# A change to a kernel

A Trainium2 kernel in Tile. Each change is traced through the code before it is run; then its result is given, and at the end why.

## The inputs

The reference program's inputs, by name, type and shape:

~~~text
x: float32 [32, 112, 256]
ctx_1024: float32 [32, 375, 256]
L0_attn_W_qkv: float32 [256, 768]
L0_attn_W_out: float32 [256, 256]
L0_xattn_Wq: float32 [256, 256]
L0_xattn_Wkv: float32 [256, 512]
L0_xattn_Wo: float32 [256, 256]
L0_xattn_rel_bias: float32 [32, 16]
L0_ffn_router_w: float32 [8, 256]
L0_ffn_gate_w: float32 [8, 256, 512]
L0_ffn_gate_b: float32 [8, 512]
L0_ffn_up_w: float32 [8, 256, 512]
L0_ffn_up_b: float32 [8, 512]
L0_ffn_down_w: float32 [8, 512, 256]
L0_ffn_down_b: float32 [8, 256]
~~~

## The kernel

This version passes the check below. Parts that the changes do not touch are left out, as marked.

~~~python
from contextlib import ExitStack
from functools import partial
import numpy as np
import concourse.bass as bass
import concourse.tile as tile
from concourse import mybir
from concourse.masks import make_identity
from concourse._compat import with_exitstack
F32 = mybir.dt.float32
I32 = mybir.dt.int32
AF = mybir.ActivationFunctionType
ALU = mybir.AluOpType
AX = mybir.AxisListType
PSUM = bass.MemoryType.PSUM
DRAM = bass.MemoryType.DRAM
B, S, D = 32, 112, 256
H, DH = 16, 16
K = 375
WINDOW = 64
NBUCKET = 32
E, FF = 8, 512
P = 128
GB = 4
NG = B // GB
GT = GB * S
KC = 125
NKC = K // KC
NC2 = D // P
NFC = FF // P
NREL = S + K - 1
# ... lines 31 to 36 stand in the diff
NPAIR = 14
NHALF = 15
NT = NPAIR + NHALF
NB = 2 * NPAIR + NHALF
TOK = B * S
ROW = D + 1 + E
NONE = E * CAP
IN_ORDER = {mybir.EngineType.PE, mybir.EngineType.DVE, mybir.EngineType.Activation}
FILLS = 28
WROW = NC2 * FF * 2 + NFC * D + 2 * NFC
def _bucket(rel):
    n = abs(rel)
    starts = (12, 16, 23, 32, 46, 64, 91)
    b = n if n < 8 else 8 + sum(n >= s for s in starts)
    return b + (16 if rel > 0 else 0)
def _one_hot_buckets():
    t = np.zeros((NBUCKET, NREL), np.float32)
    for j in range(NREL):
        t[_bucket(K - 1 - j), j] = 1.0
    return t
def _head_parity():
    odd = (np.arange(P) // DH) % 2
# ... lines 59 to 66 left out
    w_out: bass.AP,
    wq: bass.AP,
    wkv: bass.AP,
    wo: bass.AP,
    rel_bias: bass.AP,
    router_t: bass.AP,
    expert_w: bass.AP,
    down_b: bass.AP,
    one_hot: bass.AP,
    parity: bass.AP,
    out: bass.AP,
):
    nc = tc.nc
# ... lines 80 to 89 stand in the diff
    make_identity(nc, ident)
    par = const.tile([P, 2], F32, name="par")
    nc.sync.dma_start(par, parity)
    loose = {}
    def pool_order():
        traced = nc.cur_bb.bb.instructions
        mark, before_these, these, group = traced[-1], [], [], None
        def queue():
            nonlocal mark, before_these, these, group
            k = len(traced)
            while traced[k - 1] is not mark:
                k -= 1
            mark = traced[-1]
            for ins in traced[k:]:
                if ins.engine != mybir.EngineType.Pool:
                    continue
                own = loose.get(ins.name)
                if own is None or own != group:
                    before_these, these, group = these or before_these, [], own
                these.append(ins)
                for other in before_these:
                    tc.add_manual_dep(
                        ins, other.name,
# ... lines 113 to 118 left out
    keep = ctx.enter_context(tc.tile_pool(name="keep", bufs=1))
    small = ctx.enter_context(tc.tile_pool(name="small", bufs=3))
    dram = ctx.enter_context(tc.tile_pool(name="dram", bufs=1, space=DRAM))
    ps_sc = ctx.enter_context(tc.tile_pool(name="ps_sc", bufs=4, space=PSUM))
    ps_tr = ctx.enter_context(tc.tile_pool(name="ps_tr", bufs=2, space=PSUM))
    ps_pj = ctx.enter_context(tc.tile_pool(name="ps_pj", bufs=2, space=PSUM))
    def whole(name, shape, pattern, base=0, channel=0):
        i = keep.tile(shape, I32, tag="whole", name=f"{name}_i")
        nc.gpsimd.iota(i, pattern=pattern, base=base, channel_multiplier=channel)
        f = keep.tile(shape, F32, name=name)
        nc.gpsimd.tensor_copy(f, i)
        return f
    def over(v, shape, axis):
        return v.unsqueeze(axis).to_broadcast(shape)
    def row_of(ap):
        return bass.IndirectOffsetOnAxis(ap=ap, axis=0)
    with ExitStack() as att, ExitStack() as own_att:
        wpool = att.enter_context(tc.tile_pool(name="wpool", bufs=1))
        one = att.enter_context(tc.tile_pool(name="one", bufs=1))
        two = att.enter_context(tc.tile_pool(name="two", bufs=2))
        selfp = own_att.enter_context(tc.tile_pool(name="selfp", bufs=1, side="right"))
        def weight(name, ap, n, pool=wpool):
            t = pool.tile([P, NC2, n], F32, tag=name, name=name)
            nc.sync.dma_start(t, ap.rearrange("(c p) n -> p c n", p=P))
            return t
        w_qkv_sb = weight("w_qkv_sb", w_qkv, 3 * D, selfp)
        w_out_sb = weight("w_out_sb", w_out, D, selfp)
        hot = two.tile([NBUCKET, NREL], F32, tag="ct", name="hot")
        nc.sync.dma_start(hot, one_hot)
        rb = wpool.tile([NBUCKET, H], F32, name="rb")
        nc.sync.dma_start(rb, rel_bias)
        wq_sb = weight("wq_sb", wq, D)
        wkv_sb = weight("wkv_sb", wkv, 2 * D)
        wo_sb = weight("wo_sb", wo, D)
# ... lines 153 to 159 stand in the diff
        wmask = selfp.tile([S, S], F32, name="wmask")
        nc.gpsimd.memset(wmask, 0.0)
        nc.gpsimd.affine_select(
            out=wmask, in_=wmask, compare_op=ALU.is_ge, fill=MASKED,
            base=0, pattern=[[-1, S]], channel_multiplier=1,
        )
        nc.gpsimd.affine_select(
            out=wmask, in_=wmask, compare_op=ALU.is_gt, fill=MASKED,
            base=WINDOW, pattern=[[1, S]], channel_multiplier=-1,
        )
        before = keep.tile([S, E, E], F32, name="before")
        nc.gpsimd.memset(before, 1.0)
        nc.gpsimd.affine_select(
            out=before, in_=before, compare_op=ALU.is_gt, fill=0.0,
            base=0, pattern=[[1, E], [-1, E]], channel_multiplier=0,
        )
        earlier = keep.tile([S, S], F32, name="earlier")
        nc.gpsimd.memset(earlier, 1.0)
        nc.gpsimd.affine_select(
            out=earlier, in_=earlier, compare_op=ALU.is_gt, fill=0.0,
            base=0, pattern=[[1, S]], channel_multiplier=-1,
        )
        ones = keep.tile([S, P], F32, name="ones")
# ... lines 183 to 185 left out
        zeros = wpool.tile([P, ROW], F32, name="zeros")
        nc.gpsimd.memset(zeros, 0.0)
        nc.sync.dma_start(xslots[NONE:NONE + 1, :], zeros[0:1, :])
        for h in range(2):
            nc.sync.dma_start(out[TOK + h * P:TOK + (h + 1) * P, :], zeros[:, :D])
        number = whole("number", [S, B], [[S, B]], channel=1)
        vps = ps_pj.tile([P, 512], F32, tag="pj", name="vps")
        nc.tensor.matmul(vps[:H, :NREL], rb, hot, start=True, stop=True)
        by_rel = two.tile([H, NREL], F32, tag="ct", name="by_rel")
        nc.vector.tensor_copy(by_rel, vps[:H, :NREL])
        by_rel_d = dram.tile([H, NREL], F32, name="by_rel_d")
        nc.sync.dma_start(by_rel_d, by_rel)
        bias = wpool.tile([S, H, K], F32, name="bias")
        nc.sync.dma_start(
            bias,
            bass.AP(
                tensor=by_rel_d.tensor, offset=by_rel_d.offset,
                ap=[[1, S], [NREL, H], [1, K]],
            ),
        )
        all_sent, scored = [], {}
        def follow(ins, others, reason):
            for other in others:
                tc.add_manual_dep(
                    ins, other.name,
                    mybir.DependencyInfo(mybir.DependencyClass.Sync, mybir.DependencyReason.DATA),
                    reason=reason,
                )
        def padded(name, rows, n, pool=wpool):
            t = pool.tile([rows, n, H, 2 * DH], F32, name=name)
            nc.gpsimd.memset(t, 0.0)
            nc.gpsimd.memset(t[:, :, :, DH:DH + 1], 1.0)
            return t
        v_self = padded("v_self", S, GB, selfp)
        v_cross = [padded(f"v_cross{i}", KC, NKC) for i in range(2)]
        normed, self_in, cross_q, keys, turned, avs = {}, {}, {}, {}, {}, {}
        def norm(g, n):
            xg = xs[g]
            st = small.tile([S, GB, nc.vector.BN_STATS_DIM], F32, tag="st", name=f"st{g}_{n}")
# ... lines 225 to 231 stand in the diff
            nc.gpsimd.tensor_scalar(rstd, mv[:, :, 1], EPS, None, op0=ALU.add)
            nc.gpsimd.tensor_tensor(rstd, rstd, neghalf, op=ALU.pow)
            nc.gpsimd.tensor_tensor(shift, mv[:, :, 0], rstd, op=ALU.mult)
            nc.gpsimd.tensor_scalar(shift, shift, -1.0, None, op0=ALU.mult)
            normed[g, n] = xn, rstd, shift
        def scale(g, n, b2):
            xn, rstd, shift = normed[g, n][:3]
            for b in (2 * b2, 2 * b2 + 1):
                nc.scalar.activation(
                    xn[:, b, :D], xs[g][:, b, :], AF.Identity,
                    bias=shift[:, b:b + 1], scale=rstd[:, b:b + 1],
                )
            if b2 == 1:
                normed[g, n] = [xn]
        def norm_t(g, n, c):
            if c == 0:
                normed[g, n].append(keep.tile([P, NC2, GT], F32, tag="xnT", name=f"xnT{g}_{n}"))
            xn, xnT = normed[g, n]
            tp = ps_pj.tile([P, GB, S], F32, tag="pj", name=f"tp{g}_{n}_{c}")
            for b in range(GB):
                nc.tensor.transpose(tp[:, b, :], xn[:, b, c * P:(c + 1) * P], ident[:S, :S])
            nc.scalar.copy(xnT[:, c, :], tp.rearrange("p b s -> p (b s)"))
        def project(ps, w, xT):
            for k in range(NC2):
                nc.tensor.matmul(ps, w[:, k, :], xT[:, k, :], start=(k == 0), stop=(k == NC2 - 1))
        def by_parity(dst, ps):
# ... lines 258 to 275 stand in the diff
            xnT = normed[g, 1][1]
            ps = ps_pj.tile([S, 2, D], F32, tag="pj", name=f"vps{g}_{b2}")
            for i in range(2):
                b = 2 * b2 + i
                for k in range(NC2):
                    nc.tensor.matmul(
                        ps[:, i, :], xnT[:, k, b * S:(b + 1) * S], w_qkv_sb[:, k, 2 * D:3 * D],
                        start=(k == 0), stop=(k == NC2 - 1),
                    )
            nc.scalar.copy(
                v_self[:, 2 * b2:2 * b2 + 2, :, 0:DH],
                ps.rearrange("q i (h d) -> q i h d", d=DH),
            )
        def cross_queries(g, c):
            if c == 0:
                cross_q[g] = two.tile([P, NC2, 2, GT], F32, tag="q_cross", name=f"q_cross{g}")
            ps = ps_pj.tile([P, GT], F32, tag="pj", name=f"q2ps{g}_{c}")
            project(ps, wq_sb[:, :, c * P:(c + 1) * P], normed[g, 2][1])
            by_parity(cross_q[g][:, c], ps)
        def load_context(g, b):
            ct = two.tile([P, NC2, K], F32, tag="ct", name=f"ct{g}_{b}")
            nc.sync.dma_start(ct, ctx_t[g * GB + b].rearrange("(c p) k -> p c k", p=P))
            keys[g, b] = [ct]
        def cross_k(g, b, c):
            if c == 0:
                keys[g, b].append(two.tile([P, NC2, K], F32, tag="kT", name=f"kT{g}_{b}"))
            ct, kT = keys[g, b]
            ps = ps_pj.tile([P, K], F32, tag="pj", name=f"k2ps{g}_{b}_{c}")
            project(ps, wkv_sb[:, :, c * P:(c + 1) * P], ct)
            nc.scalar.copy(kT[:, c, :], ps)
        def cross_v(g, b, js):
            ct = keys[g, b][0]
            ps = ps_pj.tile([KC, len(js), D], F32, tag="pj", name=f"v2ps{g}_{b}_{js[0]}")
            for i, j in enumerate(js):
                for k in range(NC2):
                    nc.tensor.matmul(
                        ps[:, i, :], ct[:, k, j * KC:(j + 1) * KC], wkv_sb[:, k, D:2 * D],
                        start=(k == 0), stop=(k == NC2 - 1),
                    )
            nc.scalar.copy(
# ... lines 316 to 445 stand in the diff
        def choose(g):
            xnT = normed[g, 3][1]
            lg = ps_pj.tile([S, GB, E], F32, tag="pj", name=f"lg{g}")
            for b in range(GB):
                for k in range(2):
                    nc.tensor.matmul(
                        lg[:, b, :], xnT[:, k, b * S:(b + 1) * S], rw_sb[:, k, :],
                        start=(k == 0), stop=(k == NC2 - 1),
                    )
            top = small.tile([S, GB], F32, tag="top", name=f"top{g}")
            pr = small.tile([S, GB, E], F32, tag="pr", name=f"pr{g}")
            nc.vector.tensor_reduce(top, lg, AX.X, ALU.max)
            nc.vector.tensor_tensor(
                pr, lg, top.unsqueeze(2).to_broadcast([S, GB, E]), op=ALU.subtract
            )
            nc.scalar.activation(pr, pr, AF.Exp)
            probs[g] = [pr]
        def rank(g):
            pr = probs[g][0]
            tot = small.tile([S, GB], F32, tag="tot", name=f"tot{g}")
            nc.vector.tensor_reduce(tot, pr, AX.X, ALU.add)
            nc.vector.reciprocal(tot, tot)
            nc.gpsimd.tensor_tensor(
                pr, pr, tot.unsqueeze(2).to_broadcast([S, GB, E]), op=ALU.mult
            )
            mine = pr.unsqueeze(3).to_broadcast(four)
            other = pr.unsqueeze(2).to_broadcast(four)
            gt = small.tile(four, F32, tag="gt", name=f"gt{g}", bufs=1)
            eq = small.tile(four, F32, tag="eq", name=f"eq{g}", bufs=1)
# ... lines 475 to 477 left out
        def front(g):
            pr, gt, eq = probs[g]
            nc.gpsimd.tensor_tensor(
                eq, eq, before.unsqueeze(1).to_broadcast(four), op=ALU.mult
            )
            nc.gpsimd.tensor_tensor(gt, gt, eq, op=ALU.add)
        def gate(g):
            pr, gt, _ = probs.pop(g)
            rank = small.tile([S, GB, E], F32, tag="rank", name=f"rank{g}")
            nc.vector.tensor_reduce(rank, gt, AX.X, ALU.add)
            picks = small.tile([S, 2, GB, E], F32, tag="picks", name=f"picks{g}")
            nc.vector.tensor_scalar(picks[:, 0], rank, 0.5, None, op0=ALU.is_lt)
            nc.vector.tensor_scalar(picks[:, 1], rank, 1.5, None, op0=ALU.is_lt)
            nc.gpsimd.tensor_tensor(pr, pr, picks[:, 1], op=ALU.mult)
            picked[g] = picks
            gates_of[g] = pr
        def weight_gates(g):
            pr = gates_of[g]
            tot2 = small.tile([S, GB], F32, tag="tot", name=f"tot2{g}")
            nc.vector.tensor_reduce(tot2, pr, AX.X, ALU.add)
            nc.vector.tensor_scalar(tot2, tot2, 1e-9, None, op0=ALU.add)
            nc.vector.reciprocal(tot2, tot2)
            xn = normed[g, 3][0]
            gates = xn[:, :, D + 1:]
            nc.gpsimd.tensor_tensor(
                gates, pr, tot2.unsqueeze(2).to_broadcast([S, GB, E]), op=ALU.mult
            )
            nc.gpsimd.tensor_copy(xn[:, :, D], number[:, g * GB:(g + 1) * GB])
            gates_of[g] = gates
        rows_of = {}
        def count(g):
            count = ps_pj.tile([P, 2, GB * E], F32, tag="pj", name=f"count{g}")
# ... lines 510 to 512 left out
            row = small.tile([S, GB, E], F32, tag="row", name=f"row{g}")
            for b in range(GB):
                cols = slice(b * E, (b + 1) * E)
                nc.vector.tensor_tensor(
                    row[:, b, :], count[:S, 0, cols], taken[:S], op=ALU.add
                )
                nc.vector.tensor_tensor(taken, taken, count[:, 1, cols], op=ALU.add)
            rows_of[g] = row
        def address(g):
            row, picks = rows_of[g], picked.pop(g)
            part = small.tile([S, 2, GB, E], F32, tag="part", name=f"part{g}")
            at = small.tile([S, 2, GB], F32, tag="at", name=f"at{g}")
            for k in range(2):
                nc.gpsimd.tensor_tensor(part[:, k], row, picks[:, k], op=ALU.mult)
            nc.gpsimd.tensor_tensor(part[:, 1], part[:, 1], part[:, 0], op=ALU.subtract)
            nc.vector.tensor_reduce(at, part, AX.X, ALU.add)
            to = small.tile([S, 2, GB], I32, tag="to", name=f"to{g}")
            nc.vector.tensor_copy(to, at)
            rows_of[g] = to
        def send(g, b):
            to, xn = rows_of[g], normed[g, 3][0]
            for k in range(2):
                sent = nc.gpsimd.indirect_dma_start(
                    out=xslots, out_offset=bass.IndirectOffsetOnAxis(
                        ap=to[:, k, b:b + 1], axis=0),
                    in_=xn[:, b, :], in_offset=None,
                )
                tc.declare_no_dep(sent.ins, group="sent", reason="rows differ")
                tc.add_to_no_dep_group("sent", sent.ins)
                all_sent.append(sent.ins)
                loose[sent.ins.name] = "sent"
        def blank(i, after):
            n = NONE // FILLS
            part = xslots[i * n:(i + 1) * n, :].rearrange("(p n) d -> p n d", p=P)
# ... lines 547 to 549 left out
        def turn_gates(g):
            gates = gates_of.pop(g)
            tp = ps_pj.tile([E, GB, S], F32, tag="pj", name=f"gtp{g}")
# ... lines 553 to 557 left out
        def down_bias(g):
            gT = turned_gates.pop(g)
            for b2 in range(GB // 2):
                ps = ps_pj.tile([S, 2, D], F32, tag="pj", name=f"dbps{g}_{b2}")
# ... lines 562 to 565 left out
                half = xs[g][:, 2 * b2:2 * b2 + 2, :]
# ... lines 567 to 589 left out
        nc.gpsimd.affine_select(
            out=upto, in_=upto, compare_op=ALU.is_ge, fill=0.0,
            base=0, pattern=[[1, E], [-1, E]], channel_multiplier=0,
        )
        plans = {}
        def tmp(name, shape, **kw):
            return keep.tile(shape, F32, tag=name, name=f"{name}{len(plans)}", **kw)
# ... lines 597 to 603 left out
        def lay_out(which, npair, nhalf, start, have, pairs_of, blocks_of):
            kinds = [(0, npair, slice(0, npair), 2)]
# ... lines 606 to 633 left out
            own, past = tmp("own", [P, nt, E], bufs=2), tmp("past", [P, nt, E])
# ... lines 635 to 652 left out
            weigh_i = keep.tile([P, nt], I32, tag="weigh", name=f"weigh{which}", bufs=2)
# ... lines 654 to 658 left out
            for name in ("shift", "rest"):
                part = tmp("part_of", [P, nt, E])
# ... lines 661 to 669 left out
            there, rows = tmp("there", [P, nb]), tmp("rows", [P, nb])
            for out_, op, v in ((there, ALU.is_lt, "rest"), (rows, ALU.add, "shift")):
                for k, n, tiles_at, m in kinds:
                    at = slice(k * 2 * npair, k * 2 * npair + n * m)
# ... lines 674 to 686 left out
            for k, n, tiles_at, m in kinds:
                at = slice(k * 2 * npair, k * 2 * npair + n * m)
# ... lines 689 to 716 left out
        def fetch(k):
            which, i, first, n = order[k]
# ... lines 719 to 726 left out
            xg = pool_of["early" if early else "work"].tile(
                [P, 2, ROW], F32, tag="xg", name=f"xg{k}", bufs=2 if early else 5
            )
            for h in range(n):
                got = nc.gpsimd.indirect_dma_start(
                    out=xg[:, h, :], out_offset=None, in_=xslots,
                    in_offset=row_of(rows_i[:, first + h:first + h + 1]),
                )
                follow(got.ins, all_sent[:2 * B * EARLY // NG] if which == 0 else all_sent, "rows")
            fetched[k] = w, xg
        def target(k):
            which, i, first, n = order[k]
            aside, own = plans[which][2:4]
# ... lines 740 to 743 left out
            nc.vector.tensor_tensor(
                to[:, :n], xg[:, :n, D], aside[:, first:first + n], op=ALU.add
            )
            nc.vector.tensor_tensor(
                gates[:, :n], xg[:, :n, D + 1:], over(own[:, i], [P, n, E], 1), op=ALU.mult
            )
            nc.vector.tensor_reduce(gate[:, :n], gates[:, :n], AX.X, ALU.add)
            return to, gate
        def turned_in(k):
            n, xg = order[k][3], fetched[k][1]
            tp = ps_tr.tile([P, NC2, 2 * P], F32, tag="tr", name=f"xtp{k}")
            for c in range(NC2):
                for h in range(n):
                    nc.tensor.transpose(
                        tp[:, c, h * P:(h + 1) * P], xg[:, h, c * P:(c + 1) * P], ident
                    )
            xT = pool_of["work"].tile([P, NC2, 2 * P], F32, tag="xT", name=f"xT{k}")
            nc.vector.tensor_copy(xT[:, :, :n * P], tp[:, :, :n * P])
            return xT
        def hidden(k, xT, hid, f):
            st, w = order[k][3] * P, fetched[k][0]
            bias_at = 2 * NC2 * FF + NFC * D
            ps = ps_sc.tile([P, 2, 2 * P], F32, tag="sc", name=f"gu{k}_{f}")
            for m in range(2):
                for c in range(NC2):
                    lo = (m * NC2 + c) * FF + f * P
                    nc.tensor.matmul(
                        ps[:, m, :st], w[:, lo:lo + P], xT[:, c, :st],
                        start=(c == 0), stop=(c == NC2 - 1),
                    )
            sil = pool_of["work"].tile([P, 2 * P], F32, tag="sil", name=f"sil{k}_{f}")
            nc.scalar.activation(
                sil[:, :st], ps[:, 0, :st], AF.Silu, bias=w[:, bias_at + f:bias_at + f + 1]
            )
            nc.vector.scalar_tensor_tensor(
                hid[:, f, :st], ps[:, 1, :st], w[:, bias_at + NFC + f:bias_at + NFC + f + 1],
                sil[:, :st], op0=ALU.add, op1=ALU.mult,
            )
        def down(k, hid, to, gate):
            n, w = order[k][3], fetched.pop(k)[0]
            py = ps_pj.tile([P, 2, D], F32, tag="pj", name=f"py{k}")
            for h in range(n):
                for f in range(NFC):
                    lo = 2 * NC2 * FF + f * D
                    nc.tensor.matmul(
                        py[:, h, :], hid[:, f, h * P:(h + 1) * P], w[:, lo:lo + D],
                        start=(f == 0), stop=(f == NFC - 1),
                    )
            y = pool_of["work"].tile([P, 2, D], F32, tag="y", name=f"y{k}")
            for h in range(n):
                nc.scalar.mul(y[:, h, :], py[:, h, :], gate[:, h:h + 1])
                added = nc.gpsimd.indirect_dma_start(
                    out=out, out_offset=row_of(to[:, h:h + 1]), in_=y[:, h, :], in_offset=None,
                    compute_op=ALU.add,
                )
                loose[added.ins.name] = k
                if h == 1:
                    tc.declare_no_dep(added.ins, last.ins, reason="tokens of one expert differ")
                last = added
        def experts():
            fetch(2)
            xT, pending = turned_in(0), None
            for k in range(len(order)):
# ... lines 807 to 811 left out
                    if f == 1:
                        yield
                to, gate = target(k)
                yield
                if k + 1 < len(order):
                    xT = turned_in(k + 1)
                if pending is not None:
                    down(*pending)
                pending = (k, hid, to, gate)
                if k == len(order) - 2:
                    down(*pending)
                    pending = None
            down(*pending)
# ... lines 825 to 887 stand in the diff
        batches = [(g, b) for g in range(NG) for b in range(GB)]
        for i, gb in enumerate(batches):
            prior = [slot_of["c", *batches[i - 1], s] for s in range(4)] if i else [15, 16, 17, 18]
            put(slot_of["c", *batches[i - 2], 1] if i > 1 else 0, load_context, *gb)
            put(prior[1], cross_k, *gb, 0)
# ... lines 893 to 917 stand in the diff
                part()
                queue_pool()
            planning, tiles = iter(()), iter(())
            for slot in range(min(steps), max(steps) + 1):
                if slot == free_self:
                    own_att.close()
                    pool_of["early"] = ctx.enter_context(
                        tc.tile_pool(name="early", side="right", reuse_waits="tile")
                    )
                if slot == free_all:
                    att.close()
                    for name, bufs in (("wts", 5), ("work", 3)):
                        pool_of[name] = ctx.enter_context(
                            tc.tile_pool(name=name, bufs=bufs, reuse_waits="tile")
                        )
# ... lines 933 to 947 stand in the diff
                for fn in steps.get(slot, []):
                    do(fn)
                    if rest:
                        do(rest.pop(0))
                for part in rest:
                    do(part)
                next(planning, None)
                next(tiles, None)
                queue_pool()
            for _ in planning:
                next(tiles, None)
                queue_pool()
            for _ in tiles:
                queue_pool()
            queue_pool()
def kernel(**inputs):
    import concourse.bacc as _bacc
    from concourse.bass_utils import run_bass_kernel_spmd as _run
    a = {k: np.asarray(v) for k, v in inputs.items()}
    def rows(w):
        n = w.shape[-1]
        return w.reshape(E, -1, P, n).transpose(0, 2, 1, 3).reshape(E * P, -1)
    def by_slot(w):
        return w.reshape(NC2, 4, 2, DH, D).transpose(0, 2, 1, 3, 4).reshape(D, D)
    expert_w = np.concatenate([
        rows(a["L0_ffn_gate_w"]), rows(a["L0_ffn_up_w"]), rows(a["L0_ffn_down_w"]),
        rows(a["L0_ffn_gate_b"][..., None]), rows(a["L0_ffn_up_b"][..., None]),
# ... lines 975 to 991 left out
    arrays, args = {}, []
    for name, v in feeds:
        v = np.ascontiguousarray(v)
        arrays[f"in_{name}_dram"] = v
        args.append(
            nc.dram_tensor(
                f"in_{name}_dram", v.shape, mybir.dt.from_np(v.dtype), kind="ExternalInput"
            ).ap()
        )
    args.append(nc.dram_tensor("out_0_dram", (TOK + 2 * P, D), F32, kind="ExternalOutput").ap())
    with tile.TileContext(nc) as tc:
        decoder_kernel(tc, *args)
    r = _run(nc, [arrays], core_ids=[0])
    return r.results[0]["out_0_dram"][:TOK].reshape(B, S, D)
~~~

## The check

Each version is built for the chip and then run in the instruction-level simulator with its race detector on. The run must end, and the outputs must be finite and agree with the reference within bounds. A version can fail by a data race, a semaphore race, a deadlock, NaN or inf, wrong values, a read of memory that it has not written, or a refusal by the build. The simulator fills memory that was never written with NaN and refuses most reads of bytes that still belong to an earlier tile. Tile gives a tile its slot at its first write; tiles of one tag take their slots in the order in which the code first writes them, while other ready work may be reordered; a deadlock over slots is found when the kernel is built.

## Change 1, to the kernel above

~~~diff
--- before.py
+++ after.py
@@ -31,6 +31,8 @@
 MASKED = -1.0e30
 FAR = 3.0e38
 EPS = 1e-5
+NX = 5
+LAG = 4
 CAP = B * S
 EARLY = 6
 NFIRST = 10
@@ -80,10 +82,11 @@
     const = ctx.enter_context(tc.tile_pool(name="const", bufs=1))
     resid = ctx.enter_context(tc.tile_pool(name="resid", bufs=1))
     slots = ctx.enter_context(tc.tile_pool(name="slots", bufs=1, space=DRAM))
-    xs = [resid.tile([S, GB, D], F32, tag=f"x{g}", name=f"x{g}") for g in range(NG)]
+    xs = {}
     taken = resid.tile([P, E], F32, name="taken")
     xslots = slots.tile([NONE + 1, ROW], F32, name="xslots")
     def load_x(g):
+        xs[g] = resid.tile([S, GB, D], F32, tag="x", name=f"x{g}", bufs=NX)
         nc.sync.dma_start(xs[g], x[g * GB:(g + 1) * GB].rearrange("b s d -> s b d"))
     load_x(0)
     ident = const.tile([P, P], F32, name="ident")
@@ -153,7 +156,7 @@
         rw_sb = weight("rw_sb", router_t, E, keep)
         db_sb = keep.tile([E, D], F32, name="db_sb")
         nc.sync.dma_start(db_sb, down_b)
-        for g in range(1, NG):
+        for g in range(1, NX):
             load_x(g)
         neghalf = keep.tile([S, GB], F32, name="neghalf")
         nc.gpsimd.memset(neghalf, -0.5)
@@ -225,7 +228,8 @@
             mv = small.tile([S, GB, nc.vector.BN_AGGR_DIM], F32, tag="mv", name=f"mv{g}_{n}")
             rstd = small.tile([S, GB], F32, tag="rstd", name=f"rstd{g}_{n}")
             shift = small.tile([S, GB], F32, tag="shift", name=f"shift{g}_{n}")
-            xn = keep.tile([S, GB, ROW], F32, tag="xn", name=f"xn{g}_{n}", bufs=2)
+            tag, width = ("xr", ROW) if n == 3 else ("xn", D)
+            xn = keep.tile([S, GB, width], F32, tag=tag, name=f"xn{g}_{n}")
             for b in range(GB):
                 nc.vector.bn_stats(out=st[:, b, :], in_=xg[:, b, :])
                 nc.vector.bn_aggr(out=mv[:, b, :], in_=st[:, b, :])
@@ -258,18 +262,17 @@
             for p in range(2):
                 nc.scalar.mul(dst[:, p, :], ps, par[:, p:p + 1])
         def self_q(g, c):
-            if c == 0:
-                self_in[g] = (
-                    selfp.tile([P, NC2, GT], F32, tag="q_self", name=f"q_self{g}"),
-                    selfp.tile([P, NC2, 2, GT], F32, tag="k_self", name=f"k_self{g}"),
-                )
+            q = selfp.tile([P, GT], F32, tag=f"q_self{c}", name=f"q_self{g}_{c}")
             ps = ps_pj.tile([P, GT], F32, tag="pj", name=f"qps{g}_{c}")
             project(ps, w_qkv_sb[:, :, c * P:(c + 1) * P], normed[g, 1][1])
-            nc.scalar.mul(self_in[g][0][:, c, :], ps, DH ** -0.5)
+            nc.scalar.mul(q, ps, DH ** -0.5)
+            self_in[g, c] = [q]
         def self_k(g, c):
+            k = selfp.tile([P, 2, GT], F32, tag=f"k_self{c}", name=f"k_self{g}_{c}")
             ps = ps_pj.tile([P, GT], F32, tag="pj", name=f"kps{g}_{c}")
             project(ps, w_qkv_sb[:, :, D + c * P:D + (c + 1) * P], normed[g, 1][1])
-            by_parity(self_in[g][1][:, c], ps)
+            by_parity(k, ps)
+            self_in[g, c].append(k)
         def heads(v):
             return v.rearrange("q (h d) -> q h d", d=DH)
         def self_v(g, b2):
@@ -316,130 +319,142 @@
                 v_cross[b % 2][:, js[0]:js[-1] + 1, :, 0:DH],
                 ps.rearrange("q i (h d) -> q i h d", d=DH),
             )
-        def weights_of(kind, g, b, s):
-            return two.tile([S, 4, K], F32, tag="w", name=f"{kind}w{g}_{b}_{s}", bufs=3)
-        def turned_of(kind, g, b, s):
-            return two.tile([KC, NKC, 4, S], F32, tag="wT", name=f"{kind}wT{g}_{b}_{s}", bufs=3)
-        def self_score(g, b, c):
-            qT, kM = self_in[g]
-            at_b = slice(b * S, (b + 1) * S)
-            sc = [
-                ps_sc.tile([S, 2, S], F32, tag="sc", name=f"ssc{g}_{b}_{c}_{r}") for r in range(4)
-            ]
+        def scores(cross, selfs):
+            name = "_".join(str(v) for part in (cross or (), *selfs) for v in part)
+            w = two.tile([S, 4, K + S], F32, tag="w", name=f"w{name}", bufs=3)
+            low = small.tile([S, 3, 4], F32, tag="low", name=f"low{name}")
+            at = K if cross else 0
+            sc = [ps_sc.tile([S, 512], F32, tag="sc", name=f"sc{name}_{r}") for r in range(4)]
+            if cross:
+                g, b, s = cross
+                c, p = divmod(s, 2)
+                kT, q = keys[g, b][1], cross_q[g]
+                for r in range(4):
+                    rows = slice(32 * r, 32 * r + 32)
+                    scored[cross] = nc.tensor.matmul(
+                        sc[r][:, :K], q[rows, c, p, b * S:(b + 1) * S], kT[rows, c, :],
+                        start=True, stop=True,
+                    ).ins
+            if selfs:
+                g, b, s = selfs[0]
+                c, p = divmod(s, 2)
+                n, at_b = len(selfs), slice(b * S, (b + 1) * S)
+                q, k = self_in[g, c]
+                for r in range(4):
+                    rows = slice(32 * r, 32 * r + 32)
+                    nc.tensor.matmul(
+                        sc[r][:, at:at + n * S].rearrange("q (p k) -> q p k", p=n),
+                        q[rows, at_b], k[rows, p:p + n, at_b], start=True, stop=True,
+                    )
+            spans = []
+            if cross:
+                spans.append((0, K))
+            spans += [(at + i * S, at + (i + 1) * S) for i in range(len(selfs))]
             for r in range(4):
-                rows = slice(32 * r, 32 * r + 32)
-                nc.tensor.matmul(
-                    sc[r], qT[rows, c, at_b], kM[rows, c, :, at_b], start=True, stop=True
-                )
-            w = weights_of("s", g, b, c)
-            w = w[:, :, 0:2 * S].rearrange("q r (p k) -> q r p k", p=2)
-            top = small.tile([S, 4, 2], F32, tag="top_self", name=f"stop{g}_{b}_{c}")
+                for i, (lo, hi) in enumerate(spans):
+                    if cross and i == 0:
+                        c, p = divmod(cross[2], 2)
+                        add = bias[:, 8 * c + 2 * r + p, :]
+                    else:
+                        add = wmask
+                    nc.vector.tensor_tensor_reduce(
+                        out=w[:, r, lo:hi], in0=sc[r][:, lo:hi], in1=add,
+                        scale=-1.0, scalar=FAR, op0=ALU.add, op1=ALU.min,
+                        accum_out=low[:, i, r:r + 1],
+                    )
+            for i, (lo, hi) in enumerate(spans):
+                nc.gpsimd.tensor_tensor(
+                    w[:, :, lo:hi], w[:, :, lo:hi],
+                    low[:, i].unsqueeze(2).to_broadcast([S, 4, hi - lo]), op=ALU.subtract,
+                )
+            return w
+        def weigh(cross, selfs, j, w):
+            n = NKC if cross else 0
+            if j == 0:
+                name = "_".join(str(v) for part in (cross or (), *selfs) for v in part)
+                wT = two.tile([KC, NKC + 1, 4, S], F32, tag="wT", name=f"wT{name}", bufs=3)
+                if cross:
+                    turned["c", *cross] = wT, 0
+                for i, part in enumerate(selfs):
+                    turned["s", *part] = wT, n + i
+            wT, _ = turned[("c", *cross) if cross else ("s", *selfs[0])]
+            lo, m = (j * KC, KC) if j < n else (n * KC + (j - n) * S, S)
+            kind = "c" if j < n else "s"
+            tp = ps_tr.tile([KC, 4, S], F32, tag="tr", name=f"{kind}tr{wT.name}_{j}")
             for r in range(4):
+                nc.tensor.transpose(tp[:m, r, :], w[:, r, lo:lo + m], ident[:S, :S])
+            nc.scalar.activation(wT[:m, j], tp[:m], AF.Exp, scale=-1.0)
+        def average(half, cross, own):
+            sides = [("c", cross)] * bool(cross) + [("s", own)] * bool(own)
+            av = ps_pj.tile(
+                [P, len(sides), 2, S], F32, tag="pj",
+                name="av" + "_".join(f"{k}{g}_{b}_{half}" for k, (g, b) in sides),
+            )
+            if half == 0:
+                out_t = one.tile(
+                    [P, len(sides), 4, S], F32, tag="out_t",
+                    name="out_t" + "_".join(f"{k}{g}_{b}" for k, (g, b) in sides),
+                )
+                avs[cross, own] = out_t
+            for i, (k, (g, b)) in enumerate(sides):
+                for p in range(2):
+                    wT, first = turned.pop((k, g, b, 2 * half + p))
+                    n = NKC if k == "c" else 1
+                    for j in range(n):
+                        for r in range(4):
+                            h = 8 * half + 2 * r + p
+                            if k == "c":
+                                v, x = v_cross[b % 2][:, j, h, :], wT[:, j, r, :]
+                            else:
+                                v, x = v_self[:, b, h, :], wT[:S, first, r, :]
+                            nc.tensor.matmul(
+                                av[32 * r:32 * r + 32, i, p, :], v, x,
+                                start=(j == 0), stop=(j == n - 1),
+                            )
+            nc.scalar.copy(avs[cross, own][:, :, 2 * half:2 * half + 2, :], av)
+        def divide(cross, own):
+            out_t = avs[cross, own]
+            n = out_t.shape[1]
+            o = one.tile([S, n, H, DH], F32, tag="o", name=f"o{out_t.name}")
+            for i in range(n):
+                tq = ps_pj.tile([S, 4, 4, 2 * DH], F32, tag="pj", name=f"tq{out_t.name}_{i}")
+                for s in range(4):
+                    nc.tensor.transpose(
+                        tq[:, s].rearrange("q r d -> q (r d)"), out_t[:, i, s, :], ident
+                    )
+                tq = tq.rearrange("q s r d -> q (s r) d")
+                tot = small.tile([S, H], F32, tag="tot_av", name=f"tot{out_t.name}_{i}")
+                nc.vector.reciprocal(tot, tq[:, :, DH])
                 nc.vector.tensor_tensor(
-                    w[:, r], sc[r], wmask.unsqueeze(1).to_broadcast([S, 2, S]), op=ALU.add
-                )
-            nc.vector.tensor_reduce(top, w, AX.X, ALU.max)
-            nc.gpsimd.tensor_tensor(
-                w, w, top.unsqueeze(3).to_broadcast([S, 4, 2, S]), op=ALU.subtract
-            )
-            return w
-        def self_weigh(g, b, c, p, w):
-            if p == 0:
-                turned["s", g, b, c] = turned_of("s", g, b, c)
-            tp = ps_tr.tile([S, 4, S], F32, tag="tr", name=f"str{g}_{b}_{c}_{p}")
-            for r in range(4):
-                nc.tensor.transpose(tp[:, r, :], w[:, r, p, :], ident[:S, :S])
-            nc.scalar.activation(turned["s", g, b, c][:S, p], tp, AF.Exp)
-        def self_average(g, b, c):
-            wT = turned.pop(("s", g, b, c))
-            if c == 0:
-                avs[g, 1, b] = selfp.tile(
-                    [P, 4, S], F32, tag="out_t1", name=f"out_t1_{g}_{b}", bufs=2
-                )
-            av = ps_pj.tile([P, 2, S], F32, tag="pj", name=f"sav{g}_{b}_{c}")
-            for p in range(2):
-                for r in range(4):
+                    o[:, i], tq[:, :, 0:DH], tot.unsqueeze(2).to_broadcast([S, H, DH]),
+                    op=ALU.mult,
+                )
+            avs[cross, own] = o
+        def turn(cross, own):
+            o = avs[cross, own]
+            n = o.shape[1]
+            ot = ps_pj.tile([P, n, NC2, S], F32, tag="pj", name=f"ot{o.name}")
+            for i in range(n):
+                flat = o[:, i].rearrange("q h d -> q (h d)")
+                for c in range(NC2):
+                    nc.tensor.transpose(
+                        ot[:, i, c, :], flat[:, c * P:(c + 1) * P], ident[:S, :S]
+                    )
+            oT = one.tile([P, n, NC2, S], F32, tag="oT", name=f"oT{o.name}")
+            nc.scalar.copy(oT, ot)
+            avs[cross, own] = oT
+        def attended(cross, own):
+            oT = avs.pop((cross, own))
+            sides = [(cross, wo_sb)] * bool(cross) + [(own, w_out_sb)] * bool(own)
+            ps = ps_pj.tile([S, len(sides), D], F32, tag="pj", name=f"ops{oT.name}")
+            for i, ((g, b), w) in enumerate(sides):
+                for c in range(NC2):
                     nc.tensor.matmul(
-                        av[32 * r:32 * r + 32, p, :], v_self[:, b, 8 * c + 2 * r + p, :],
-                        wT[:S, p, r, :], start=True, stop=True,
-                    )
-            nc.scalar.copy(avs[g, 1, b][:, 2 * c:2 * c + 2, :], av)
-        def cross_score(g, b, s):
-            c, p = divmod(s, 2)
-            kT = keys[g, b][1]
-            w = weights_of("c", g, b, s)
-            low = small.tile([S, 4], F32, tag="low", name=f"clow{g}_{b}_{s}")
-            sc = [ps_sc.tile([S, K], F32, tag="sc", name=f"csc{g}_{b}_{s}_{r}") for r in range(4)]
-            for r in range(4):
-                rows = slice(32 * r, 32 * r + 32)
-                scored[g, b, s] = nc.tensor.matmul(
-                    sc[r], cross_q[g][rows, c, p, b * S:(b + 1) * S], kT[rows, c, :],
-                    start=True, stop=True,
-                ).ins
-            for r in range(4):
-                nc.vector.tensor_tensor_reduce(
-                    out=w[:, r, :], in0=sc[r], in1=bias[:, 8 * c + 2 * r + p, :],
-                    scale=-1.0, scalar=FAR, op0=ALU.add, op1=ALU.min,
-                    accum_out=low[:, r:r + 1],
-                )
-            nc.gpsimd.tensor_tensor(
-                w, w, low.unsqueeze(2).to_broadcast([S, 4, K]), op=ALU.subtract
-            )
-            return w
-        def cross_weigh(g, b, s, j, w):
-            if j == 0:
-                turned["c", g, b, s] = turned_of("c", g, b, s)
-            tp = ps_tr.tile([KC, 4, S], F32, tag="tr", name=f"ctr{g}_{b}_{s}_{j}")
-            for r in range(4):
-                nc.tensor.transpose(tp[:, r, :], w[:, r, j * KC:(j + 1) * KC], ident[:S, :S])
-            nc.scalar.activation(turned["c", g, b, s][:, j], tp, AF.Exp, scale=-1.0)
-        def cross_average(g, b, half):
-            v = v_cross[b % 2]
-            if half == 0:
-                avs[g, 2, b] = one.tile([P, 4, S], F32, tag="out_t2", name=f"out_t2_{g}_{b}")
-            av = ps_pj.tile([P, 2, S], F32, tag="pj", name=f"cav{g}_{b}_{half}")
-            for p in range(2):
-                wT = turned.pop(("c", g, b, 2 * half + p))
-                for j in range(NKC):
-                    for r in range(4):
-                        nc.tensor.matmul(
-                            av[32 * r:32 * r + 32, p, :], v[:, j, 8 * half + 2 * r + p, :],
-                            wT[:, j, r, :], start=(j == 0), stop=(j == NKC - 1),
-                        )
-            nc.scalar.copy(avs[g, 2, b][:, 2 * half:2 * half + 2, :], av)
-        def divide(g, n, b):
-            out_t = avs[g, n, b]
-            tq = ps_pj.tile([S, 4, 4, 2 * DH], F32, tag="pj", name=f"tq{g}_{n}_{b}")
-            for s in range(4):
-                nc.tensor.transpose(
-                    tq[:, s].rearrange("q r d -> q (r d)"), out_t[:, s, :], ident
-                )
-            tq = tq.rearrange("q s r d -> q (s r) d")
-            tot = small.tile([S, H], F32, tag="tot_av", name=f"tot{g}_{n}_{b}")
-            pool = selfp if n == 1 else one
-            o = pool.tile([S, H, DH], F32, tag=f"o{n}", name=f"o{g}_{n}_{b}")
-            nc.vector.reciprocal(tot, tq[:, :, DH])
-            nc.vector.tensor_tensor(
-                o, tq[:, :, 0:DH], tot.unsqueeze(2).to_broadcast([S, H, DH]), op=ALU.mult
-            )
-            avs[g, n, b] = o
-        def turn(g, n, b):
-            o = avs[g, n, b].rearrange("q h d -> q (h d)")
-            ot = ps_pj.tile([P, NC2, S], F32, tag="pj", name=f"ot{g}_{n}_{b}")
-            for c in range(NC2):
-                nc.tensor.transpose(ot[:, c, :], o[:, c * P:(c + 1) * P], ident[:S, :S])
-            pool = selfp if n == 1 else one
-            oT = pool.tile([P, NC2, S], F32, tag=f"oT{n}", name=f"oT{g}_{n}_{b}")
-            nc.scalar.copy(oT, ot)
-            avs[g, n, b] = oT
-        def attended(g, n, b):
-            oT, w = avs.pop((g, n, b)), (w_out_sb, wo_sb)[n - 1]
-            ps = ps_pj.tile([S, D], F32, tag="pj", name=f"ops{g}_{n}_{b}")
-            for c in range(NC2):
-                nc.tensor.matmul(
-                    ps, oT[:, c, :], w[:, c, :], start=(c == 0), stop=(c == NC2 - 1)
-                )
-            nc.vector.tensor_tensor(xs[g][:, b, :], xs[g][:, b, :], ps, op=ALU.add)
+                        ps[:, i, :], oT[:, i, c, :], w[:, c, :],
+                        start=(c == 0), stop=(c == NC2 - 1),
+                    )
+            for i, ((g, b), w) in enumerate(sides):
+                nc.vector.tensor_tensor(xs[g][:, b, :], xs[g][:, b, :], ps[:, i, :], op=ALU.add)
         gates_of, picked = {}, {}
         probs = {}
         four = [S, GB, E, E]
@@ -825,63 +840,62 @@
         steps, averages, items = {}, {}, {}
         def put(slot, fn, *args):
             steps.setdefault(slot, []).append(partial(fn, *args))
-        def put_average(slot, fn, *args):
-            averages.setdefault(slot, []).append(partial(fn, *args))
-        def finish(slot, g, n, b):
-            for i, fn in ((0, divide), (2, turn), (3, attended)):
-                put(slot + i, fn, g, n, b)
         def put_norm(norm_at, norm_t_at, g, n):
             put(norm_at, norm, g, n)
             for c in range(NC2):
-                put(norm_at + 1 + c, scale, g, n, c)
+                put(norm_at + 1, scale, g, n, c)
+            for c in range(NC2):
                 put(norm_t_at, norm_t, g, n, c)
-        def put_self_inputs(g, norm_at, norm_t_at, q_at, k_at, v_at):
+        def put_self_inputs(g, norm_at, norm_t_at, at, v_at):
             put_norm(norm_at, norm_t_at, g, 1)
             for c in range(NC2):
-                put(q_at, self_q, g, c)
-                put(k_at, self_k, g, c)
-                put(v_at + c, self_v, g, c)
+                put(at[c], self_q, g, c)
+                put(at[c], self_k, g, c)
+                put(v_at[c], self_v, g, c)
         def put_queries(g, norm_at, norm_t_at, q_at):
             put_norm(norm_at, norm_t_at, g, 2)
             for c in range(NC2):
                 put(q_at + c, cross_queries, g, c)
-        def put_route(g, norm_at):
-            put_norm(norm_at, norm_at + 3, g, 3)
+        def put_route(g, norm_at, norm_t_at):
+            put_norm(norm_at, norm_t_at, g, 3)
             for i, fn in enumerate((choose, rank, front, gate, weight_gates, count, address)):
-                put(norm_at + 4 + i, fn, g)
+                put(norm_t_at + 1 + i, fn, g)
             for b in range(GB):
-                put(norm_at + 11 + b, send, g, b)
-            put(norm_at + 10, turn_gates, g)
-            put(norm_at + 12, down_bias, g)
+                put(norm_t_at + 8 + b, send, g, b)
+            put(norm_t_at + 7, turn_gates, g)
+            put(norm_t_at + 9, down_bias, g)
         lead = 20
         slot_of = {}
-        def place(slot, it):
-            items[slot] = it
-            slot_of[it] = slot
+        def place(slot, kind, *parts):
+            cross, selfs = items.get(slot, (None, []))
+            if kind == "c":
+                cross = parts[0]
+            else:
+                selfs = list(parts)
+            items[slot] = cross, selfs
+            for part in parts:
+                slot_of[kind, *part] = slot
+        base = {g: lead + g * 4 * GB for g in range(NG + 1)}
         for b in range(GB):
             for c in range(NC2):
-                place(2 * b + c, ("s", 0, b, c))
-                place(9 + 2 * b + c, ("s", 1, b, c))
-        base, slot = {}, lead
-        for g in range(NG):
-            base[g] = slot
-            for b in range(GB):
-                for s in range(4):
-                    place(slot, ("c", g, b, s))
-                    slot += 1
-                    if s % 2 and g + 2 < NG:
-                        place(slot, ("s", g + 2, b, s // 2))
-                        slot += 1
-        base[NG] = slot
-        for g in range(NG):
-            for b in range(GB):
-                finish(slot_of["s", g, b, 1] + 4, g, 1, b)
-                finish(slot_of["c", g, b, 3] + 4, g, 2, b)
-        for g in range(NG):
-            for b in range(GB):
-                for i in range(2):
-                    put_average(slot_of["s", g, b, i] + 3, self_average, g, b, i)
-                    put_average(slot_of["c", g, b, 2 * i + 1] + 3, cross_average, g, b, i)
+                for g, first in ((0, 0), (1, 9)):
+                    place(first + 2 * b + c, "s", (g, b, 2 * c), (g, b, 2 * c + 1))
+            for s in range(4):
+                for g in range(NG):
+                    place(base[g] + 4 * b + s, "c", (g, b, s))
+                for g in range(2, NG):
+                    place(base[g - 2] + LAG + 4 * b + s, "s", (g, b, s))
+        for half in range(2):
+            for kind in "cs":
+                for g in range(NG):
+                    for b in range(GB):
+                        slot = slot_of[kind, g, b, 2 * half + 1] + 3
+                        averages.setdefault((slot, half), {})[kind] = g, b
+        for (slot, half), sides in averages.items():
+            if half == 1:
+                both = sides.get("c"), sides.get("s")
+                for i, fn in ((1, divide), (3, turn), (4, attended)):
+                    put(slot + i, fn, *both)
         for i in range(FILLS):
             after = divmod(i // 4, GB) + (i % 4,)
             put(slot_of["c", *after], blank, i, after)
@@ -893,25 +907,27 @@
             put(prior[2], cross_k, *gb, 1)
             put(prior[3], cross_v, *gb, (0, 1))
             put(slot_of["c", *gb, 0], cross_v, *gb, (2,))
-        put_self_inputs(0, -5, -2, -2, -1, -1)
-        put_self_inputs(1, 0, 5, 7, 8, 10)
-        put_self_inputs(2, 12, 20, 20, 21, 22)
+        put_self_inputs(0, -5, -2, (-1, -1), (-1, 0))
+        put_self_inputs(1, 0, 5, (7, 8), (10, 11))
         put_queries(0, 14, 17, 18)
         for g in range(NG):
             if g:
-                put_route(g - 1, base[g] + 10)
+                put_route(g - 1, base[g] + 7, base[g] + 9)
             if g + 1 < NG:
-                put_queries(g + 1, base[g] + 6, base[g] + 9, base[g] + 10)
-            if g + 3 < NG:
-                end = base[g + 1]
-                put_self_inputs(g + 3, end - 6, end - 3, end, end + 1, end + 2)
-        put_route(NG - 1, base[NG] + 6)
-        free_self, free_all = base[NG - 2] + 7, base[NG] + 7
+                put_queries(g + 1, base[g] + 11, base[g] + 13, base[g] + 14)
+            if g + 2 < NG:
+                put_self_inputs(
+                    g + 2, base[g] - 2, base[g] + 1, (base[g] + 2, base[g] + LAG),
+                    (base[g] + 6, base[g] + 7),
+                )
+            if g >= NX:
+                put(base[g - NX + 1] + 22, load_x, g)
+        put_route(NG - 1, base[NG] + 6, base[NG] + 9)
+        free_self, free_all = base[NG - 2] + LAG + 7, base[NG] + 7
         plan_at = {base[EARLY + 1] + 4: first_plan, base[NG] + 16: later_plan}
         for k in range(2):
             put(base[EARLY + 1] + 12 + k, fetch, k)
         made = {}
-        kinds = {"s": (self_score, self_weigh, 2), "c": (cross_score, cross_weigh, NKC)}
         with tc.manual_schedule(engines=IN_ORDER):
             queue_pool = pool_order()
             def do(part):
@@ -933,15 +949,18 @@
                     tiles = experts()
                 if slot in plan_at:
                     planning = plan_at[slot]()
-                if (it := items.get(slot)) is not None:
-                    made[it] = kinds[it[0]][0](*it[1:])
+                if slot in items:
+                    made[slot] = scores(*items[slot])
                 parts = []
-                if (it := items.get(slot - 2)) is not None:
-                    _, weigh, n = kinds[it[0]]
-                    parts = [partial(weigh, *it[1:], j, made[it]) for j in range(n)]
+                if slot - 2 in items:
+                    cross, selfs = items[slot - 2]
+                    w = made.pop(slot - 2)
+                    n = NKC * bool(cross) + len(selfs)
+                    parts = [partial(weigh, cross, selfs, j, w) for j in range(n)]
                 queue_pool()
-                for fn in averages.get(slot, []):
-                    do(fn)
+                for half in range(2):
+                    if sides := averages.get((slot, half)):
+                        do(partial(average, half, sides.get("c"), sides.get("s")))
                 for part in parts[:2]:
                     do(part)
                 rest = parts[2:]
~~~

### Trace

1. Hunks in order.
- Constants `NX = 5`, `LAG = 4`.
- `xs` becomes a dict of tiles on tag "x", 5 slots; `load_x` makes the tile.
- The preload loop stops at NX.
- `xn` goes from one tag with bufs=2 to tags "xn" (width D) and "xr" (width ROW), each with keep's one slot.
- `self_q`/`self_k` write per-half tiles in `selfp`, tags q_self0/1 and k_self0/1.
- Scores, weigh, average, divide, turn and attended are merged for cross and self. `w` is [S,4,487], `wT` is [125,4,4,112], and `out_t`, `o`, `oT` move to pool `one`, which has bufs=1.
- The slot plan is rewritten: 16 slots per group, averages keyed (slot, half), new norm, route and load slots.
- The driver loop calls `scores`, `weigh` and `average` from that plan.

2. x rotation. Group 5 takes group 0's slot. `put(base[g - NX + 1] + 22, load_x, g)` gives base[1]+22 = 58. Group 0's route is put at (base[1]+7, base[1]+9), so `down_bias` falls at base[1]+18 = 54 and `norm(5,1)` at base[3]-2 = 66. Groups 6 and 7 shift by 16 each, with the same gaps. Groups 0 to 4 are preloaded. The printed users lie between load and reuse; the tail of `down_bias` is left out, so its output DMA cannot be read here.

3. Does single-slot "xn" wedge? The first write of a new tile is `scale` on ScalarE; the last read of the old one is the transposes of `norm_t`. The scale and norm_t slots are (-4,-2), (1,5), (15,17), (19,21), (32,33), then base-1/base+1 and base+12/base+13 alternating. Each scale follows the previous norm_t. "xr": sends end at base[g+1]+20 and the next norm comes at +23. For the last group, sends of group 6 end at base[7]+20 = base[8]+4, before base[8]+6. Both tags close.

4. Does `norm(g+1,2)` see the completed self residual? Self item (b=3,s=3) of group g+1 sits at base[g-1]+4+15 = base[g]+3, average at +6, attended at +10, norm at +11. For group 0 the last attended is at slot 14, and it is put before `put_queries(0, 14, ...)`. Values are ordered.

5. `v_self` is rewritten at base+6 and base+7. The preceding group's last average is at base+6, and a slot runs its averages before its steps. For group 1 the rewrites are at 10 and 11, against a last average at 10. This is ordered too.

6. Operands. The cross score fills columns 0..374 and selfs fill 375..486 of a 512-column bank, so one bank suffices. A self-only item uses 0..223. `tensor_tensor_reduce` reads one PSUM and one SBUF input. `scale=-1.0` with min matches the later `activation(..., scale=-1.0)`: exp(-(w-low)), the same form for both kinds. `wT[:m, j]` is written for m=112 and read at `:S`. Self index `first` is 3 beside a cross item and 0 or 1 without one. Names and indices agree.

7. Space. In `one`/`two`, w grows 3×1792 = 5376 B, wT 5376 B, and out_t, o, oT together 3712 B. resid drops 3×4096 = 12288 B and selfp drops 3584+1024+896 B. The net is below zero while selfp lives. The later total cannot be formed from the printed lines.

8. Slots of `out_t`. It formerly had `bufs=2` for self items and now has one slot. Is every new first write issued after the old tile's last read, or at least able to wait for it? Steady state: half 0 of batch b is averaged at base+4b+4, half 1 at base+4b+6, divide at base+4b+7, next half 0 at base+4b+8. Self items are aligned by LAG=4 and share the call. This holds.

9. Prologue, group 0: items at slots 2b+c. Half 0 is averaged at 2b+3, half 1 at 2b+4, divide at 2b+5, turn at 2b+7, attended at 2b+8. The next batch's half 0 is also at 2b+5, and the driver issues averages before steps. So the ScalarE copy into the new `out_t` is queued ahead of the PE transposes of `divide` that release the old one. ScalarE must stand still until those PE transposes run. Can PE reach them?

10. Slot 5: `average(0, None, (0,1))` puts av in one "pj" slot, and its copy waits for `divide(None,(0,0))`. PE next does two weigh transposes into the two "tr" slots, whose earlier Exps precede the blocked copy. Then `divide` comes first in the steps and takes the other pj slot, freed by earlier work. The transposes run and the copy proceeds. Slot 5 survives.

11. Slot 7: `average(0, None, (0,2))` makes out_t for (0,2). Its ScalarE copy waits for out_t of (0,1), read last by `divide(None,(0,1))` (half 1 at 6, +1 = 7). steps[7] also has `turn(None,(0,0))` (half 1 at 4, +3 = 7). `averages` holds (4,1) before (6,1), so steps[7] begins turn(0,0), divide(0,1).
- av of (0,2) holds pj slot A; its reader is the stuck copy.
- `ot` of turn takes pj slot B; its reader `nc.scalar.copy(oT, ot)` is behind the stuck copy on ScalarE.
- `tq` of divide(0,1) needs a third pj slot, and `ps_pj` has bufs=2.

The divide transposes wait for a pj slot, the pj slots wait for ScalarE, and ScalarE's head waits for the divide transposes.

12. Can reordering break the ring? The section runs under `tc.manual_schedule(engines=IN_ORDER)` with PE, DVE and Activation in that set, and the Trainium skill's PSUM page states that the ScalarE queue is strict FIFO. Tiles of tag "pj" are first written in code order, so tq cannot precede ot. Self-only slots have two weigh parts, so `rest` is empty and changes nothing. The ring recurs at slot 9 and in group 1's prologue at 16 and 18.

13. Weighing: the numerical path, the x rotation and the xn tags hold on the printed lines. The single `out_t` slot, with prologue batches two slots apart and a turn ahead of the divide, closes a cycle over the pj and out_t slots on every schedule that respects the in-order engines. The forecast is that the build reports a deadlock over slots before any value is computed. The remaining doubt is the unprinted lines and a space total that cannot be formed.

Verdict before the run: it deadlocks (chance of passing: 10 in 100).

### Result

The version deadlocked.

~~~text
DeadlockException: Deadlock detected!
Tile x5_4555 (needed by I-4556, InstDMACopy from kernel.py::90) is waiting for a slot of tag 'x' of pool 'resid' (bufs=5); all of that tag's slots are held by x0_65, x1_121, x2_123, x3_125, x4_127.
Tile ct0_2_1317 (needed by I-1318, InstDMACopy from kernel.py::300) is waiting for a slot of tag 'ct' of pool 'two' (bufs=2); all of that tag's slots are held by ct0_0_306, ct0_1_308.
Tile out_ts0_2_607 (needed by I-616, InstTensorCopy from kernel.py::414) is waiting for a slot of tag 'out_t' of pool 'one' (bufs=1); all of that tag's slots are held by out_ts0_1_498.
Tile tqout_ts0_1_498_0_636 (needed by I-637, InstMatmult from kernel.py::422) is waiting for a slot of tag 'pj' of pool 'ps_pj' (bufs=2); all of that tag's slots are held by avs0_2_0_606, otoout_ts0_0_411_521_630.
If the tiles on a line above must be live at the same time, raise bufs= for their tag or give some of them another tag.
  line 1021, in kernel: with tile.TileContext(nc) as tc:
~~~

## Trying a fix

Step 11 found it: out_ts0_2 waits for out_ts0_1, whose reader tqout_ts0_1 waits for the two pj slots held by avs0_2_0 and the ot of turn. The x5 and ct0_2 waits stand behind this ring. Turning at +2 keeps turn out of the prologue's divide slots.

~~~diff
--- before.py
+++ after.py
@@ -895,5 +895,5 @@
             if half == 1:
                 both = sides.get("c"), sides.get("s")
-                for i, fn in ((1, divide), (3, turn), (4, attended)):
+                for i, fn in ((1, divide), (2, turn), (4, attended)):
                     put(slot + i, fn, *both)
         for i in range(FILLS):
~~~

At slots 5, 7, 9, 16 and 18 divide now heads the steps and takes the free pj slot; at 14 only attended precedes it, and DVE releases that tile. Turn follows divide by one slot, so o is still read before its next write, and attended at +4 keeps oT and the norms in order. No tile grows. The unprinted space total and a fault later than this ring remain the risk. Chance of passing: 80 in 100.

The patched version passed the check.

The run confirms that the build gets past the ring with one `out_t` slot and that the check passes; the patched version was not run on a chip. The patch cures the fault. It gives up the empty slot between `divide` and `turn`. At slots 8, 10, 12, 17, 19 and 21 of the prologue, `attended` and the next batch's `turn` now share a slot, with `attended` put first; no printed place needs the same mend.

## Why change 1 failed

The deciding rule comes from the code and the message: under `manual_schedule` ScalarE runs in order, and a tag's tiles are given slots in the order of their first writes. A copy that waits for an old tile must therefore not stand ahead of a copy whose PSUM slot that tile's last reader needs. Before the change self tiles had `tag="out_t1"` with `bufs=2`, so the copy in the prologue had a free slot.

On a chip. The build stops while the instructions are being ordered, so no program exists and nothing reaches a chip.

The trace in hindsight. The forecast was right. Steps 9 to 11 decided it, and the message names the tiles that step 11 derived.

Step 2 left the tail of `down_bias` open because its lines are left out, and step 7 left a later space total open. The patched version keeps the x rotation and every tile size, so its pass settles both for the check. The run showed no second fault.

To carry over. When tiles of two kinds are merged under one tag with fewer slots, replay the schedule where batches follow closest, the prologue here. For each in-order engine, check whether a write waiting for the tag's old tile stands ahead of the copies that free the PSUM slots its last reader needs.
